# A change to a kernel

A Trainium2 kernel in raw Bass. Each change is traced through the code before it is run; then its result is given, and at the end why.

## The inputs

From the reference program:

~~~python
kernel_name = 'mk_adaln_ffn_d2_seqx_r8_31f2a5'
~~~

The reference program's inputs, by name, type and shape:

~~~text
x: float32 [4, 256, 256]
fside_BxSxS_0: float32 [4, 256, 256]
cond_512: float32 [4, 64]
L0_cond_w: float32 [256]
L0_cond_u: float32 [256]
L0_ffn_ln_w: float32 [256]
L0_ffn_ff_ln_w: float32 [256]
L0_ffn_wq: float32 [256, 2048]
L0_ffn_wk: float32 [256, 512]
L0_ffn_wv: float32 [256, 512]
L0_ffn_wo: float32 [2048, 256]
L0_ffn_gate_w: float32 [256, 8]
L0_ffn_w1: float32 [8, 256, 896]
L0_ffn_w3: float32 [8, 256, 896]
L0_ffn_w2: float32 [8, 896, 256]
L1_cond_w: float32 [256]
L1_cond_u: float32 [256]
L1_ffn_w_gate: float32 [704, 256]
L1_ffn_w_up: float32 [704, 256]
L1_ffn_w_down: float32 [256, 704]
L1_ffn_up_reorder_index: int32 [256]
L1_ffn_down_reorder_index: int32 [704]
~~~

## The kernel

This version passes the check below. Parts that the changes do not touch are left out, as marked.

~~~python
import numpy as np
import concourse.bass as bass
from concourse import mybir
from contextlib import ExitStack
F32 = mybir.dt.float32
F16 = mybir.dt.float16
I32 = mybir.dt.int32
U32 = mybir.dt.uint32
ALU = mybir.AluOpType
ACT = mybir.ActivationFunctionType
AX = mybir.AxisListType
P = 128
B, S, D = 4, 256, 256
TT = S // P
NT = B * TT
C = D // P
# ... lines 17 to 20 left out
MT = 2 * B * S // P + NE - 1
# ... lines 22 to 31 left out
PAIR = 2 * S
# ... lines 33 to 41 left out
def constants():
    pos = np.arange(S, dtype=np.float32)
# ... lines 44 to 49 left out
    before = (np.arange(P)[:, None] < np.arange(P)[None, :]).astype(np.float32)
# ... lines 51 to 56 left out
def build(nc, t, out):
    ctx = ExitStack()
    with ctx:
        def sb(name, shape, dt=F32):
            return ctx.enter_context(nc.sbuf_tensor(name, shape, dt))
        def sem(name):
            return ctx.enter_context(nc.semaphore(name))
        def cut(region, offset, count, dt=F32):
            v = region[:, offset:offset + count]
            return v if dt == F32 else v.bitcast(dt)
        CN = P + BLK + P + P + NE + MT + P + NT + 2 * S
        con = sb("con", [P, CN])
        ident = con[:, 0:P]
        mask = con[:, P:P + BLK]
        before = con[:, P + BLK:2 * P + BLK]
# ... lines 72 to 79 left out
        rope_cos = con[:, o:o + S]
        rope_sin = con[:, o + S:o + 2 * S]
# ... lines 82 to 105 left out
        cond_buf = (recurrence_buffers(10240), recurrence_buffers(6912))
# ... lines 107 to 136 left out
        tf = sb("tf", [P, 6, B])
        dec = sb("dec", [P, 2, 2, C])
        decay = sb("decay", [P, 2, C, B])
# ... lines 140 to 155 left out
                  for region in (x_in.rearrange("p b n -> p (b n)"), w_up)]
        wmax = sb("wmax", [P, NI])
        winv = sb("winv", [P, NI])
        wscale = sb("wscale", [P, 3, NI])
        didx = sb("didx", [IQ, NI], I32)
        pb2 = ctx.enter_context(nc.psum_tensor("pb2", [P, 2, 512], F32))
        pb = [pb2[:, i, :] for i in range(2)]
        sc2 = ctx.enter_context(nc.psum_tensor("sc2", [P, 2, 512], F32))
        pt2 = ctx.enter_context(nc.psum_tensor("pt2", [P, 2, 512], F32))
        po = ctx.enter_context(nc.psum_tensor("po", [P, 512], F32))
        pw = ctx.enter_context(nc.psum_tensor("pw", [P, 512], F32))
        rt = sb("rt", [P, 14, NT * NE])
        prefix = sb("prefix", [P, 4, NT * NE // 2 + (NT + 1) * NE])
        sums_from = NT * NE // 2
        lg, M1, M2, MK, prod2, pos, prod = (rt[:, k, :] for k in range(7))
        m8 = rt[:, 7, :]
        i8 = rt[:, 8, :].bitcast(U32)
        car = prefix[:, 3, sums_from:]
        idf = rt[:, 11, 0:2 * NT]
        gts = rt[:, 12, :].rearrange("p (k n) -> p k n", n=NT)
        ex8 = rt[:, 13, :].rearrange("p (k n) -> p k n", n=NE)
        exi = sb("exi", [P, 2, NE], I32)
        slotf = sb("slotf", [P, 2, NT])
        sloti = sb("sloti", [P, 2, NT], I32)
        cmp = sb("cmp", [P, MT * NE])
        tmap = sb("tmap", [P, 1, MT])
        tmi = sb("tmi", [1, MT], I32)
        endi = sb("endi", [1, NE], I32)
        identb = sb("identb", [P, P], F16)
        zeros = sb("zeros", [P, P], F16)
        rs = sb("rs", [P, 10, NT])
        place = sb("place", [P, 2, 2 * NT], I32)
        placef = sb("placef", [P, 2, 2 * NT])
        row_ids = sb("row_ids", [P, MT], I32)
        h2_dram = nc.dram_tensor("h2_dram", (NT * P, D), F32).ap()
        scale_dram = nc.dram_tensor("scale_dram", (2 * INTER + D,), F32).ap()
        ys_dram = nc.dram_tensor("ys_dram", (SLOTS, D), F32).ap()
# ... lines 193 to 199 stand in the diff
            "av_done ohi_done olo_done zeros_ready wo_step wo_done x1a_done "
            "ssq2_ready rstd2_ready h2_ready h2T_done h2T_copied gate_tile d_ready ge_ready mk_ready rank_done tmap_ready "
            "cmp_ready hot_ready ids_done ids_ready identb_ready "
            "rq_ready rqT_done rq_copied ratio1_copied wscale_ready xsum_ready "
            "w_ready xT_done xT_copied upa_done upb_done silu_a_done silu_b_done inner_a_done inner_b_done "
            "hT_done hT_copied hTlo_done w2hi_done w2lo_done down_done y_copied "
            "x1_ready sgx_ready qx_ready qxT_done qxT_copied gatep_done upp_done gate_ready inner_ready "
            "inv_ready scaled_ready fold_ready fold_high fold_low xinv_ready xout_ready xscaled_ready qt_ready qtT_done qtT_copied dn_done yo_read yo_ready").split()
        s = {n: sem(n) for n in names}
        s_f = [sem(f"f_in{b}") for b in range(B)]
        s_x = [sem(f"x_in{b}") for b in range(B)]
        s_w = [sem(f"w_in{k}") for k in range(RING)]
        s_xs = [sem(f"xs_in{k}") for k in range(4)]
        s_y = [sem(f"y_out{k}") for k in range(2)]
        s_g = [sem(f"gather_in{k}") for k in range(len(GROUPS))]
        s_o = [sem(f"out_out{k}") for k in range(2)]
        block = ctx.enter_context(nc.Block())
        def tokens(a, b):
            return a[b].rearrange("(i p) d -> p i d", p=P)
        def load_expert(eng, e):
            base = (e % RING) * WEXP
            n = C * FF
            eng.dma_start(wreg[:, base:base + n].rearrange("p (c n) -> p c n", c=C),
                          t["L0_ffn_w1"][e].rearrange("(c p) n -> p c n", p=P)).then_inc(s_w[e % RING], 16)
            eng.dma_start(wreg[:, base + n:base + 2 * n].rearrange("p (c n) -> p c n", c=C),
                          t["L0_ffn_w3"][e].rearrange("(c p) n -> p c n", p=P)).then_inc(s_w[e % RING], 16)
            eng.dma_start(wreg[:, base + 2 * n:base + WEXP].rearrange("p (c n) -> p c n", c=FC),
                          t["L0_ffn_w2"][e].rearrange("(c p) n -> p c n", p=P)).then_inc(s_w[e % RING], 16)
        def shifted_keys(engine, U, l, b):
            for c in range(C):
                last = engine.tensor_scalar(U[:, 1, c * S:(c + 1) * S], fT[:, b, c * S:(c + 1) * S], wu[:, 2 * l + 1, c:c + 1], 30.0,
                                            ALU.add, ALU.min)
            last.then_inc(s["ku_ready"], 1)
        @block.sync
        def _(sp):
            sp.dma_start(ident, t["consts"][:, 0:P]).then_inc(s["ident_in"], 16)
            sp.dma_start(cond[:, :, :], t["cond_512"].rearrange("(a b) n -> a b n", a=1).to_broadcast([P, B, 64]))\
                .then_inc(s["par_in"], 16)
            with nc.allow_non_contiguous_dma(reason="short vectors, one element a partition"):
                for k, n in enumerate(("L0_cond_w", "L0_cond_u", "L1_cond_w", "L1_cond_u")):
# ... lines 240 to 245 left out
            sp.dma_start(ffln[:, :], t["L0_ffn_ff_ln_w"].rearrange("(a n) -> a n", a=1).to_broadcast([P, D]))\
# ... lines 247 to 290 left out
                      19: piece(down, 1, 0), 22: piece(ratio, 3, 1)}
            return x_slot, y_slot
        wo_banks = (pb[1], pw)
        def query_bank(u):
            return pb[u % 2] if u < LAG else pb[0]
        def within(u, lag):
            return lag <= u < QU + lag
        @block.tensor
        def _(pe):
            pe.wait_ge(s["ident_in"], 16)
            for b in range(B):
                pe.wait_ge(s_f[b], 16)
                if b >= 2:
                    pe.wait_ge(s["fT_copied"], b - 1)
                for c in range(C):
                    for i in range(TT):
                        last = nc.tensor.transpose(pb[b % 2][:, c * S + i * P:c * S + (i + 1) * P],
                                                   f_tok[:, b, i, c * P:(c + 1) * P], ident)
                last.then_inc(s["fT_done"], 1)
            def keep_clock(bank, count):
                for _ in range(count):
                    nc.tensor.matmul(bank.rearrange("p (a n) -> p a n", a=4), zeros[:, :],
                                     zeros.rearrange("p (a n) -> p a n", a=1).to_broadcast([P, 4, P]), start=True, stop=True)
            def ratio_transposes(n):
                pe.wait_ge(s["ratT_ready"], n + 1)
                if n >= 2:
                    pe.wait_ge(s["x0_ready"], n - 1)
                for i in range(TT):
                    for c in range(C):
                        last = nc.tensor.transpose(sc2[:, n % 2, i * D + c * P:i * D + (c + 1) * P],
                                                   cond_buf[0][4][:, c * S + i * P:c * S + (i + 1) * P], ident)
                last.then_inc(s["rat_done"], 1)
            def hidden_transposes(b):
                pe.wait_ge(s["xn_ready"], b + 1)
                if b >= 2:
                    pe.wait_ge(s["hlo_done"], b - 1)
                for c in range(C):
                    for i in range(TT):
# ... lines 329 to 337 stand in the diff
                    last = nc.tensor.matmul(bank, w(a), m(b), start=first and k == 0, stop=final and k == 2)
                return last
            def proj(n, bank, col, pair):
                for c in range(C):
                    last = split_products(bank[:, :], lambda a: qkv16[:, a, c, col:col + HD],
                                          lambda a: hT[:, a, c, pair * PAIR:(pair + 1) * PAIR], c == 0, c == C - 1)
                last.then_inc(s["proj_done"], 1)
            pe.wait_ge(s["zeros_ready"], 2)
            keep_clock(po[:, :], 12)
            pe.wait_ge(s["con_in"], 16)
            pe.wait_ge(s["norm_in"], 48)
            pe.wait_ge(s["hlo_done"], B)
            pe.wait_ge(s["hi_done"], B)
            pe.wait_ge(s["qkvhi_done"], 1)
            pe.wait_ge(s["qkvlo_done"], 1)
            pe.wait_ge(s["fT_copied"], B)
            for n in range(KU):
                if n >= 2:
                    pe.wait_ge(s["swap_done"], n - 1)
                proj(n, pb[n % 2], H * HD + (n % KVH) * HD, n // KVH)
                if n >= 2:
                    pe.wait_ge(s["vlo_done"], n - 1)
                for c in range(C):
                    last = split_products((po, pw)[n % 2][:, :], lambda a: hT[:, a, c, n * P:(n + 1) * P],
                                          lambda a: qkv16[:, a, c, (H + KVH) * HD:QKV], c == 0, c == C - 1)
                last.then_inc(s["v_done"], 1)
            pe.wait_ge(s["qkvlo_done"], 2)
            def scores(u, buf):
                pe.wait_ge(s["radd_done"], KU + u + 1)
                if u >= 1:
                    pe.wait_ge(s["max_done"], u)
                kv, pair = (u % H) // (H // KVH), u // H
                for b in range(2):
                    for qb in range(2):
                        o, w = (0, P) if qb == 0 else (P, 2 * P)
                        last = nc.tensor.matmul(sc2[:, b, o:o + w], qr[:, buf, b * S + qb * P:b * S + (qb + 1) * P],
                                                kT[:, kv, pair * PAIR + b * S:pair * PAIR + b * S + w],
                                                start=True, stop=True)
                last.then_inc(s["score_done"], 1)
            def prob_transposes(u, buf):
# ... lines 378 to 380 left out
                for b in range(2):
                    for k in range(3):
                        last = nc.tensor.transpose(pt2[:, b, k * P:(k + 1) * P], pr[:, buf, b, k * P:(k + 1) * P], ident)
                last.then_inc(s["pT_done"], 1)
            def weighted_values(u, buf):
# ... lines 386 to 389 left out
                for b in range(2):
                    for kb in range(2):
                        o, w = (0, S) if kb == 0 else (2 * P, P)
                        last = split_products(po[:, b * S + kb * P:b * S + kb * P + w],
# ... lines 394 to 396 left out
            def route_transposes(i):
# ... lines 398 to 402 left out
                for c in range(C):
                    last = nc.tensor.transpose(pb[i % 2][:, c * P:(c + 1) * P], h2[:, i, c * P:(c + 1) * P], ident)
# ... lines 405 to 428 left out
            def step(u, parity):
# ... lines 430 to 434 left out
                if u in (1, 2):
                    keep_clock(pw[:, :], 4)
# ... lines 437 to 444 left out
            pe.wait_ge(s["zeros_ready"], 2)
# ... lines 446 to 455 left out
            for k in range(2 * NT):
                if k % NT == 0:
                    pe.wait_ge(s["hot_ready"], k // NT + 1)
                last = nc.tensor.matmul(pw[:, 0:MT], hot_place[:, k, :], hot_tile[:, k, :], start=k == 0, stop=k == 2 * NT - 1)
            last.then_inc(s["ids_done"], 1)
            keep_clock(pt2[:, 1, :], 12)
            def ratio_piece(b, i, bank):
                pe.wait_ge(s["ratT_ready"], B + b + 1)
                for c in range(C):
                    last = nc.tensor.transpose(bank[:, D + c * P:D + (c + 1) * P],
                                               cond_buf[1][4][:, c * S + i * P:c * S + (i + 1) * P], ident)
                if i == TT - 1:
                    last.then_inc(s["rat_done"], 1)
# ... lines 469 to 483 left out
            def x_transposes(n, k, piece=None):
# ... lines 485 to 489 left out
                for c in range(C):
                    last = nc.tensor.transpose(po[:, c * P:(c + 1) * P], xs[k][:, c * P:(c + 1) * P], ident)
                last.then_inc(s["xT_done"], 1)
            def up(n, parity, base, part):
                lo, w = (0, FA) if part == 0 else (FA, FB)
                for m in range(2):
                    bank = (pb[m] if part == 0 else sc2[:, m])[:, 0:w]
# ... lines 497 to 499 left out
                last.then_inc(s["upa_done" if part == 0 else "upb_done"], 1)
            def h_transposes(n):
# ... lines 502 to 504 left out
                for c in range(FC):
                    last = nc.tensor.transpose(pt2[:, c // 4, c % 4 * P:(c % 4 + 1) * P], hh[:, c * P:(c + 1) * P], ident)
                last.then_inc(s["hT_done"], 1)
            def down(n, parity, piece=None):
# ... lines 509 to 512 left out
                if piece:
                    piece(pw)
                for c in range(FC):
                    last = split_products(pw[:, 0:D], lambda a: hhT[:, a, c, :], lambda a: w2s[parity][a][:, c, :], c == 0, c == FC - 1)
# ... lines 517 to 545 left out
            def quantised_transposes(i):
                group = [g for g, (first, count) in enumerate(GROUPS) if first <= i < first + count][0]
# ... lines 548 to 555 left out
            def first_products(i, m):
                for k in range(2):
                    bank = (sc2[:, k] if m == 0 else pb[k])[:, 0:IH]
# ... lines 559 to 583 left out
            def down_quantised(i):
# ... lines 585 to 589 left out
                for c in range(NI):
                    last = nc.tensor.matmul(pw[:, 0:D], qtT[i % 2][0:IQ, c, :], q1d[0:IQ, c, :], start=c == 0, stop=c == NI - 1)
# ... lines 592 to 597 left out
            keep_clock(pt2[:, 1, :], 10)
# ... lines 599 to 604 left out
            keep_clock(pt2[:, 1, :], 10)
            inner_transposes(0)
            keep_clock(pt2[:, 1, :], 16)
# ... lines 608 to 611 left out
            for i in range(3, NT):
# ... lines 613 to 618 left out
                keep_clock(pt2[:, 1, :], 2)
            inner_transposes(NT - 2)
            down_quantised(NT - 3)
            keep_clock(pt2[:, 1, :], 3)
            down_quantised(NT - 2)
            inner_transposes(NT - 1)
            keep_clock(pt2[:, 1, :], 4)
            down_quantised(NT - 1)
        @block.scalar
        def _(act):
            links = [0]
            def link(ins):
                links[0] += 1
                ins.then_inc(s["act_link"], 1)
                act.wait_ge(s["act_link"], links[0])
            for b in range(B):
                act.dma_start(f_tok[:, b], tokens(t["fside_BxSxS_0"], b)).then_inc(s_f[b], 16)
            def copy_fT(b):
                act.wait_ge(s["fT_done"], b + 1)
                nc.scalar.copy(fT[:, b, :], pb[b % 2][:, :]).then_inc(s["fT_copied"], 1)
            def exponential_of_keys(n, parity, bufs):
                E = bufs[0][:, parity]
                first = bufs is cond_buf[0]
                act.wait_ge(s["kmin_ready" if first else "ku_ready"], n + 1)
                nc.scalar.activation(E[:, 1, :], E[:, 1, :], ACT.Exp).then_inc(s["ek_ready"], 1)
            def exponential_of_sums(n, parity, bufs):
                U = bufs[1][:, parity]
                act.wait_ge(s["ku_ready"], n + 1)
                nc.scalar.activation(U[:, 1, :], U[:, 1, :], ACT.Exp).then_inc(s["uexp_ready"], 1)
# ... lines 648 to 651 left out
            exponential_of_keys(0, 0, cond_buf[0])
            copy_fT(1)
            act.wait_ge(s["tfsum"], 1)
            nc.scalar.activation(tf[:, 1, :], tf[:, 0, :], ACT.Exp, scale=-1.0).then_inc(s["tf_exp"], 1)
            link(nc.scalar.activation(dec[:, 0, :, :], wu[:, 0:4:2, :], ACT.Exp))
            nc.scalar.activation(dec[:, 1, :, :], dec[:, 0, :, :], ACT.Exp, scale=-1.0).then_inc(s["dec_exp"], 1)
            exponential_of_sums(0, 0, cond_buf[0])
            copy_fT(2)
            copy_fT(3)
            exponentials_of_batch(1, 1, cond_buf[0])
            for b in range(B):
                act.wait_ge(s_x[b], 16)
                nc.scalar.activation(sg[:, b, :], x_in[:, b, :], ACT.Sigmoid).then_inc(s["sg_exp"], 1)
            def split_high():
                act.wait_ge(s["qkv_in"], 48)
                for c in range(C):
                    for q in range(2):
                        nc.scalar.activation(qkv16[:, 0, c, 0:20 * HD].rearrange("p (h q i) -> p h q i", q=2, i=HD // 2)[:, :, q, :],
                                             stage[:, c, q:20 * HD:2].rearrange("p (h i) -> p h i", i=HD // 2), ACT.Copy, scale=WS)
                nc.scalar.activation(qkv16[:, 0, :, 20 * HD:], stage[:, :, 20 * HD:], ACT.Copy, scale=WS).then_inc(s["qkvhi_done"], 1)
            def squares(b):
                act.wait_ge(s["x0_ready"], b + 1)
                for i in range(TT):
                    last = nc.scalar.activation(t1[:, b % 2, i * D:(i + 1) * D], x0[:, b * TT + i, :], ACT.Square,
                                                accum_out=ssq[:, 0, b * TT + i:b * TT + i + 1])
                last.then_inc(s["ssq_ready"], 1)
            def normalise_rows(b):
                act.wait_ge(s["rstd_ready"], b + 1)
                if b >= 1:
                    act.wait_ge(s["hTp_done"], b)
                for i in range(TT):
                    k = b * TT + i
                    last = nc.scalar.activation(xn[:, i * D:(i + 1) * D], x0[:, k, :], ACT.Copy, scale=ssq[:, 2, k:k + 1])
                last.then_inc(s["xn_ready"], 1)
            def hidden_high(b):
                act.wait_ge(s["hTp_done"], b + 1)
                for c in range(C):
                    last = nc.scalar.activation(hT[:, 0, c, b * S:(b + 1) * S], pt2[:, b % 2, c * S:(c + 1) * S],
                                                ACT.Copy, scale=wln[:, c:c + 1])
                last.then_inc(s["hi_done"], 1)
            act.wait_ge(s["norm_in"], 48)
            for b in range(B):
                squares(b)
                if b >= 1:
                    hidden_high(b - 1)
                normalise_rows(b)
                if b + 2 < B:
                    exponentials_of_batch(b + 2, b % 2, cond_buf[0])
                if b == 1:
                    split_high()
            hidden_high(B - 1)
            HH = HD // 2
            def swap_halves(n, bank, parity):
                act.wait_ge(s["rope_done"], n + 1)
                if n >= 2:
                    act.wait_ge(s["radd_done"], n - 1)
                nc.scalar.copy(t2[0:HH, parity, :], bank[HH:HD, :])
                nc.scalar.copy(t2[HH:HD, parity, :], bank[0:HH, :]).then_inc(s["swap_done"], 1)
            def exponentials(u, parity):
                act.wait_ge(s["max_done"], u + 1)
                for b in range(2):
                    for qb in range(2):
                        o, w = (0, P) if qb == 0 else (P, 2 * P)
                        k = 2 * b + qb
                        last = nc.scalar.activation(pr[:, parity, b, o:o + w], pr[:, parity, b, o:o + w], ACT.Exp,
                                                    bias=mx[:, parity, k:k + 1], scale=-1.0,
                                                    accum_out=sums[:, parity, 0, k:k + 1])
                last.then_inc(s["exp_done"], 1)
            def pT_high(u, parity):
                act.wait_ge(s["pT_done"], u + 1)
                if u >= 2:
                    act.wait_ge(s["av_done"], u - 1)
                nc.scalar.copy(pT[:, parity, 0], pt2[:, :, 0:BLK]).then_inc(s["pThi_done"], 1)
            def o_high(u):
                act.wait_ge(s["av_done"], u + 1)
                if u >= 2:
                    act.wait_ge(s["wo_step"], u - 1)
                nc.scalar.copy(oT[:, u % 2, 0, :], po[:, :]).then_inc(s["ohi_done"], 1)
            for n in range(KU):
                swap_halves(n, pb[n % 2], n % 2)
                act.wait_ge(s["v_done"], n + 1)
                nc.scalar.copy(v16[:, 0, n, :], (po, pw)[n % 2][:, :]).then_inc(s["vhi_done"], 1)
            def wo_high(u):
                hs = slice(u * 4, u * 4 + 4)
                act.wait_ge(s["wo_in"], 16)
# ... lines 737 to 755 left out
            def copy_h2T(i):
# ... lines 757 to 759 left out
                nc.scalar.copy(h2T[:, i % 2, :], pb[i % 2][:, 0:D]).then_inc(s["h2T_copied"], 1)
# ... lines 761 to 809 left out
            for n in range(MT + 1):
                parity = n % 2
                if n in exponentials_at:
                    b = exponentials_at[n]
                    exponentials_of_batch(B + b, b % 2, cond_buf[1])
                if n < MT:
# ... lines 816 to 818 left out
                    nc.scalar.activation(silu_out[:, 0:FA], pb[0][:, :], ACT.Silu).then_inc(s["silu_a_done"], 1)
# ... lines 820 to 834 left out
                if n >= 1:
                    act.wait_ge(s["down_done"], n + 1)
                    if n in y_slot:
                        y_slot[n](pw)
                    act.wait_ge(s_y[1 - parity], 16 * ((n + 1) // 2))
                    nc.scalar.activation(ysb[:, 1 - parity, :], pw[:, 0:D], ACT.Copy, scale=1.0 / WS).then_inc(s["y_copied"], 1)
# ... lines 841 to 863 left out
            def gate_of_tile(i):
                act.wait_ge(s["gatep_done"], i + 1)
                group = [g for g, (first, count) in enumerate(GROUPS) if first <= i < first + count][0]
# ... lines 867 to 897 left out
            nc.scalar.activation(tf[:, 1, 0:1], ident[:, 0:1], ACT.Silu)
# ... lines 899 to 903 left out
            scaled_inner(2)
            copy_qxT(4)
            copy_qtT(1)
            scaled_input(4)
            for j in range(2, NT):
                if j + 1 < NT:
                    scaled_inner(j + 1)
                if j + 2 < NT:
                    gate_of_tile(j + 2)
                if j + 3 < NT:
                    copy_qxT(j + 3)
                copy_qtT(j)
        @block.vector
        def _(dve):
            links = [0]
            V = nc.vector
            def link(ins):
                links[0] += 1
                ins.then_inc(s["dve_link"], 1)
                dve.wait_ge(s["dve_link"], links[0])
            def clamp_keys(b):
                dve.wait_ge(s["fT_copied"], b + 1)
                if b >= 2:
                    dve.wait_ge(s["u_used"], b - 1)
                V.tensor_scalar(cond_buf[0][0][:, b % 2, 1, :], fT[:, b, :], 30.0, None, ALU.min).then_inc(s["kmin_ready"], 1)
            clamp_keys(0)
            dve.wait_ge(s["par_in"], 16 * 5)
            shifted_keys(V, cond_buf[0][1][:, 0], 0, 0)
            V.tensor_reduce(out=tf[:, 0, :], in_=cond[:, :, :], axis=AX.X, op=ALU.add).then_inc(s["tfsum"], 1)
            dve.wait_ge(s["tf_exp"], 1)
            link(V.tensor_scalar(tf[:, 2, :], tf[:, 1, :], 1.0, None, ALU.add))
            link(V.reciprocal(tf[:, 3, :], tf[:, 2, :]))
            V.tensor_scalar(tf[:, 4, :], tf[:, 3, :], 0.5, 0.5, ALU.mult, ALU.add)
            link(V.tensor_scalar(tf[:, 5, :], tf[:, 3, :], 0.2, 0.8, ALU.mult, ALU.add))
            dve.wait_ge(s["dec_exp"], 1)
            for l in range(2):
                for c in range(C):
# ... lines 941 to 970 stand in the diff
                V.tensor_tensor(x0[:, TT * b:TT * (b + 1), :].rearrange("p i n -> p (i n)"), sc2[:, b % 2, :], sg[:, b, :], ALU.mult)\
                    .then_inc(s["x0_ready"], 1)
            def hidden_low(b):
                dve.wait_ge(s["hi_done"], b + 1)
                if b == 0:
                    dve.wait_ge(s["norm_in"], 48)
                for c in range(C):
                    last = V.scalar_tensor_tensor(hT[:, 1, c, b * S:(b + 1) * S], pt2[:, b % 2, c * S:(c + 1) * S], wln[:, c:c + 1],
# ... lines 979 to 991 stand in the diff
                if w == 2:
                    return stage[:, c, h0 * HD + q:h1 * HD:2].rearrange("p (h i) -> p h i", i=HD // 2)
                return qkv16[:, w, c, h0 * HD:h1 * HD].rearrange("p (h q i) -> p h q i", q=2, i=HD // 2)[:, :, q, :]
            def low_lanes(c, q, h0, h1):
                return V.scalar_tensor_tensor(lanes(1, c, q, h0, h1), lanes(2, c, q, h0, h1), WS, lanes(0, c, q, h0, h1),
                                              ALU.mult, ALU.subtract)
            for c in range(C):
                for q in range(2):
                    low_lanes(c, q, H, H + KVH)
            V.scalar_tensor_tensor(qkv16[:, 1, :, (H + KVH) * HD:], stage[:, :, (H + KVH) * HD:], WS, qkv16[:, 0, :, (H + KVH) * HD:],
                                   ALU.mult, ALU.subtract).then_inc(s["qkvlo_done"], 1)
            hidden_low(B - 1)
            def rope(n, bank, parity):
                dve.wait_ge(s["proj_done"], n + 1)
                if n >= 2:
                    dve.wait_ge(s["radd_done"], n - 1)
                V.tensor_tensor(t1[:, parity, :].rearrange("p (b n) -> p b n", b=2), bank[:, :].rearrange("p (b n) -> p b n", b=2),
                                rope_cos.rearrange("p (a n) -> p a n", a=1).to_broadcast([P, 2, S]), ALU.mult)\
                    .then_inc(s["rope_done"], 1)
            def batches_of(x):
                return x.rearrange("p (b n) -> p b n", b=2)
            def times_sin(n):
                dve.wait_ge(s["swap_done"], n + 1)
                V.tensor_tensor(batches_of(t2[:, n % 2, :]), batches_of(t2[:, n % 2, :]),
                                rope_sin.rearrange("p (a n) -> p a n", a=1).to_broadcast([P, 2, S]), ALU.mult).then_inc(s["sin_done"], 1)
            def v_low(i):
                dve.wait_ge(s["vhi_done"], i + 1)
                V.tensor_tensor(v16[:, 1, i, :], (po, pw)[i % 2][:, :], v16[:, 0, i, :], ALU.subtract).then_inc(s["vlo_done"], 1)
            for n in range(KU + 1):
                if n < KU:
                    rope(n, pb[n % 2], n % 2)
                if n >= 1:
                    times_sin(n - 1)
                    v_low(n - 1)
                if n < 2 * C:
                    last = low_lanes(n // 2, n % 2, 0, H)
                    if n == 2 * C - 1:
                        last.then_inc(s["qkvlo_done"], 1)
            def normalise(u, parity):
                dve.wait_ge(s["exp_done"], u + 1)
                V.reciprocal(sums[:, parity, 1, :], sums[:, parity, 0, :]).then_inc(s["recip_done"], 1)
                dve.wait_ge(s["recip_done"], u + 1)
                inverse = sums[:, parity, 1, :].rearrange("p (b q) -> p b q", b=2)
                for qb in range(2):
                    o, w = (0, P) if qb == 0 else (P, 2 * P)
                    last = V.tensor_tensor(pr[:, parity, :, o:o + w], pr[:, parity, :, o:o + w],
                                           inverse[:, :, qb:qb + 1].to_broadcast([P, 2, w]), ALU.mult)
                last.then_inc(s["norm_done"], 1)
            def row_max(u, parity):
# ... lines 1041 to 1044 left out
                for b in range(2):
                    for qb in range(2):
                        o, w = (0, P) if qb == 0 else (P, 2 * P)
                        k = 2 * b + qb
                        last = V.tensor_tensor_reduce(out=pr[:, parity, b, o:o + w], in0=sc2[:, b, o:o + w], in1=mask[:, o:o + w],
                                                      scale=-SCALE, scalar=3e38, op0=ALU.add, op1=ALU.min,
# ... lines 1051 to 1058 left out
            def residual(pair, k):
                dve.wait_ge(s["wo_done"], pair + 1)
                rows = x0[:, 4 * pair + 2 * k:4 * pair + 2 * k + 2, :].rearrange("p i n -> p (i n)")
                V.scalar_tensor_tensor(rows, wo_banks[k][:, :], 1.0 / (WS * WS), rows, ALU.mult, ALU.add).then_inc(s["x1a_done"], 1)
            def wo_low(u):
                hs = slice(u * 4, u * 4 + 4)
# ... lines 1065 to 1105 left out
            iota = iota_e.rearrange("p (a e) -> p a e", a=1).to_broadcast([P, NT, NE])
            link(V.tensor_copy(idfv, i8.rearrange("p (i e) -> p i e", e=NE)[:, :, 0:2]))
            V.tensor_tensor(te(M1), iota, idfv[:, :, 0:1].to_broadcast([P, NT, NE]), ALU.is_equal)
            V.tensor_tensor(te(M2), iota, idfv[:, :, 1:2].to_broadcast([P, NT, NE]), ALU.is_equal)
            link(V.tensor_tensor(gts[:, :, 0], m8v[:, :, 1], m8v[:, :, 0], ALU.subtract))
            V.tensor_tensor(MK, M1, M2, ALU.add).then_inc(s["mk_ready"], 1)
            dve.sem_inc(s["d_ready"], 1)
            dve.wait_ge(s["ge_ready"], 1)
            link(V.tensor_scalar(gts[:, :, 2], gts[:, :, 1], 1.0, None, ALU.add))
            link(V.reciprocal(gts[:, :, 3], gts[:, :, 2]))
# ... lines 1116 to 1118 left out
            dve.wait_ge(s["zeros_ready"], 2)
            dve.wait_ge(s["rank_done"], 1)
            link(V.tensor_copy(prefix[:, 0, sums_from + NE:], po[:, 256:256 + NT * NE]))
            for k in range(3):
                src = prefix[:, k]
                link(V.tensor_tensor(before_by(prefix[:, k + 1], 0), before_by(src, 0), before_by(src, NE << k), ALU.add))
            V.tensor_tensor(pos, po[:, 128:128 + NT * NE], car[:, 0:NT * NE], ALU.add)
            link(V.tensor_scalar(exi[:, 0, :], car[:, NT * NE:], float(P - 1), None, ALU.add))
            link(V.tensor_scalar(exi[:, 1, :], exi[:, 0, :], 7, None, ALU.logical_shift_right))
            link(V.tensor_copy(ex8[:, 1, :], exi[:, 1, :]))
            link(V.tensor_tensor_scan(out=ex8[:, 2, :], data0=ones[:, 0:NE], data1=ex8[:, 1, :], initial=0.0, op0=ALU.mult, op1=ALU.add))
            link(V.tensor_tensor(ex8[:, 3, :], ex8[:, 2, :], ex8[:, 1, :], ALU.subtract))
            link(V.tensor_scalar(ex8[:, 4, :], ex8[:, 3, :], float(P), None, ALU.mult))
            link(V.tensor_tensor(te(pos), te(pos), ex8[:, 4:5, :].to_broadcast([P, NT, NE]), ALU.add))
            V.tensor_tensor(prod, pos, M1, ALU.mult)
            link(V.tensor_tensor(prod2, pos, M2, ALU.mult))
            V.tensor_reduce(out=slotf[:, 0, :], in_=te(prod), axis=AX.X, op=ALU.add)
            link(V.tensor_reduce(out=slotf[:, 1, :], in_=te(prod2), axis=AX.X, op=ALU.add))
# ... lines 1137 to 1139 left out
            V.tensor_tensor(cmpv, ex8[:, 2:3, :].to_broadcast([P, MT, NE]),
                            iota_t.rearrange("p (t a) -> p t a", a=1).to_broadcast([P, MT, NE]), ALU.is_le).then_inc(s["cmp_ready"], 1)
# ... lines 1142 to 1148 left out
            V.tensor_reduce(out=tmap[:, 0, :], in_=cmpv, axis=AX.X, op=ALU.add).then_inc(s["cmp_ready"], 1)
            dve.wait_ge(s["dve_link"], links[0])
            def over(x, n):
                return x.rearrange("p (k a) -> p k a", a=1).to_broadcast([P, x.shape[1], n])
            link(V.tensor_tensor(hot_tile, iota_t.rearrange("p (a n) -> p a n", a=1).to_broadcast([P, 2 * NT, MT]),
# ... lines 1154 to 1158 left out
            V.tensor_scalar(endi[0:1, :], ex8[0:1, 2, :], 1.0, None, ALU.add)
            for k in range(2):
                V.tensor_tensor(hot_place[:, k * NT:(k + 1) * NT], iota_p.rearrange("p (a n) -> p a n", a=1).to_broadcast([P, NT, P]),
                                over(placef[:, 1, k * NT:(k + 1) * NT], P), ALU.is_equal).then_inc(s["hot_ready"], 1)
            dve.wait_ge(s["ids_done"], 1)
            V.tensor_copy(row_ids[:, :], pw[:, 0:MT]).then_inc(s["ids_ready"], 1)
            V.tensor_copy(identb[:, :], ident).then_inc(s["identb_ready"], 1)
            dve.wait_ge(s["identb_ready"], 1)
            dve.sem_inc(s["tmap_ready"], 1)
            def round_e4m3(link, dst, v, g):
                link(V.tensor_scalar(g.bitcast(I32), v.bitcast(I32), 0x7F800000, None, ALU.bitwise_and))
                link(V.tensor_scalar(g, g, FP8_LEAST, MAGIC, ALU.max, ALU.mult))
                link(V.tensor_tensor(v, v, g, ALU.add))
                return V.tensor_tensor(dst, v, g, ALU.subtract)
            def recurrence_pieces(b):
                E2, U2, fwd, bwd, rat = cond_buf[1]
                n, parity = B + b, b % 2
                def channel_scans(c):
                    a = decay[:, 1, c, b:b + 1].to_broadcast([P, S])
                    for k in range(2):
                        src = E2[:, parity, k, c * S:(c + 1) * S]
                        V.tensor_tensor_scan(out=fwd[:, k, c * S:(c + 1) * S], data0=a, data1=src, initial=0.0,
                                             op0=ALU.mult, op1=ALU.add)
                        last = V.tensor_tensor_scan(out=bwd[:, k, c * S:(c + 1) * S][:, ::-1], data0=a, data1=src[:, ::-1],
                                                    initial=0.0, op0=ALU.mult, op1=ALU.add)
                    return last
                def first_scans():
                    dve.wait_ge(s["u_ready"], n + 1)
                    if b >= 1:
                        dve.wait_ge(s["ratT_ready"], n)
# ... lines 1189 to 1191 left out
                def add():
                    link(V.tensor_tensor(fwd[:, :, :], fwd[:, :, :], bwd[:, :, :], ALU.add))
                    V.tensor_tensor(fwd[:, :, :], fwd[:, :, :], U2[:, parity], ALU.add).then_inc(s["u_used"], 1)
                    dve.wait_ge(s["u_used"], n + 1)
                    link(V.tensor_scalar(fwd[:, 1, :], fwd[:, 1, :], 1e-8, None, ALU.max))
                def invert(c):
                    return V.reciprocal(bwd[:, 1, c * S:(c + 1) * S], fwd[:, 1, c * S:(c + 1) * S])
                def divide():
                    link(invert(1))
                    dve.wait_ge(s["rat_done"], n)
                    V.scalar_tensor_tensor(rat, fwd[:, 0, :], tf[:, 5, b:b + 1], bwd[:, 1, :], ALU.mult, ALU.mult)\
                        .then_inc(s["ratT_ready"], 1)
                return [first_scans, second_scans, add, lambda: invert(0), divide]
            def weight_pieces(m):
# ... lines 1206 to 1210 left out
                def scale():
                    dve.wait_ge(s["rows_in"], 32 * NI + 16 if down else (m + 1) * (16 * NI))
                    link(V.tensor_reduce(out=wm, in_=r3, axis=AX.X, op=ALU.max, apply_absolute_value=True))
                    link(V.reciprocal(wi, wm))
                    V.tensor_scalar(wscale[0:q, m, 0:k], wm, 1.0 / FP8_MAX, None, ALU.mult).then_inc(s["wscale_ready"], 1)
                    link(V.tensor_scalar(wi, wi, FP8_MAX, None, ALU.mult))
                def divide():
                    link(V.tensor_tensor(r3, r3, wi.rearrange("p (k a) -> p k a", a=1).to_broadcast([q, k, n]), ALU.mult))
# ... lines 1219 to 1221 left out
                def round_up():
                    link(V.tensor_tensor(r, r, g, ALU.add))
# ... lines 1224 to 1228 left out
            def silu(n, part):
                lo, hi = (0, FA) if part == 0 else (FA, FF)
                b = pb[1][:, 0:FA] if part == 0 else sc2[:, 1, 0:FB]
                done = s["inner_a_done" if part == 0 else "inner_b_done"]
                dve.wait_ge(s["silu_a_done" if part == 0 else "silu_b_done"], n + 1)
                if part == 0 and (not isinstance(n, int) or n >= 1):
# ... lines 1235 to 1272 left out
            def combine(g):
                first, count = GROUPS[g]
                dve.wait_ge(s_g[g], 32 * count)
                for k in range(2):
                    for i in range(first, first + count):
                        last = V.scalar_tensor_tensor(x1[:, i, :], y12[:, k, i, :], gts[:, i, 3 + k:4 + k], x1[:, i, :], ALU.mult, ALU.add)
# ... lines 1279 to 1281 left out
            def scale_of_rows(at, value, i, n, done):
# ... lines 1283 to 1285 left out
                link(V.reciprocal(inverse, out))
                V.tensor_scalar(raised, inverse, 2.0 ** 20, None, ALU.mult).then_inc(done, 1)
            def nearest_e4m3(dst, v, raised, g):
                link(V.tensor_scalar(g.bitcast(I32), raised.bitcast(I32), 0x7F800000, 0x00400000, ALU.bitwise_and, ALU.bitwise_or))
                link(V.scalar_tensor_tensor(v, g, FP8_LEAST * MAGIC, v, ALU.max, ALU.add))
# ... lines 1291 to 1321 left out
            def output_rows(i):
# ... lines 1323 to 1326 left out
                V.scalar_tensor_tensor(yo[:, k, :], pw[:, 0:D], rs[:, 7, i:i + 1], srow[:, 2 * INTER:], ALU.mult, ALU.mult)\
# ... lines 1328 to 1359 left out
        def _(pool):
            G = nc.gpsimd
            links = [0]
            def link(ins):
                links[0] += 1
                ins.then_inc(s["pool_link"], 1)
                pool.wait_ge(s["pool_link"], links[0])
            G.memset(zeros[:, :], 0.0).then_inc(s["zeros_ready"], 1)
            G.memset(prefix[:, :, :], 0.0).then_inc(s["zeros_ready"], 1)
            link(G.memset(nhalf[:, :], -0.5))
            def rstd(first, count, done):
                link(G.tensor_scalar(ssq[:, 1, first:first + count], ssq[:, 0, first:first + count], 1.0 / D, EPS, ALU.mult, ALU.add))
                G.tensor_tensor(ssq[:, 2, first:first + count], ssq[:, 1, first:first + count], nhalf[:, 0:count], ALU.pow).then_inc(done, 1)
            def recurrence_inputs(l, b):
                n = l * B + b
                E, U = cond_buf[l][0][:, b % 2], cond_buf[l][1][:, b % 2]
                if l == 0:
                    pool.wait_ge(s["fT_copied"], b + 1)
                if n >= 2:
                    pool.wait_ge(s["u_used"], n - 1)
                if l == 0:
                    pool.wait_ge(s["ek_ready"], b + 1)
                    G.tensor_tensor(E[:, 0, :], E[:, 1, :], fT[:, b, :], ALU.mult).then_inc(s["e_ready"], 1)
                else:
                    G.tensor_scalar(E[:, 1, :], fT[:, b, :], 30.0, None, ALU.min)
                if n >= 1:
                    if n == 1:
                        pool.wait_ge(s["ku_ready"], 1)
                    shifted_keys(G, U, l, b)
                pool.wait_ge(s["uexp_ready"], n + 1)
                if l == 1:
                    G.tensor_tensor(E[:, 0, :], E[:, 1, :], fT[:, b, :], ALU.mult)
                link(G.tensor_tensor(U[:, 0, :], U[:, 1, :], fT[:, b, :], ALU.mult))
                G.tensor_tensor(U, U, E, ALU.subtract).then_inc(s["u_ready"], 1)
# ... lines 1394 to 1399 left out
            def rotated(n, parity, dst):
                pool.wait_ge(s["sin_done"], n + 1)
                G.tensor_tensor(dst, t1[:, parity, :], t2[:, parity, :], ALU.add).then_inc(s["radd_done"], 1)
            def rope_sum(n, parity):
                pool.wait_ge(s["swap_done"], n + 1)
                G.tensor_tensor(t2[:, parity, :].rearrange("p (b n) -> p b n", b=2), t2[:, parity, :].rearrange("p (b n) -> p b n", b=2),
                                rope_sin.rearrange("p (a n) -> p a n", a=1).to_broadcast([P, 2, S]), ALU.mult).then_inc(s["sin_done"], 1)
# ... lines 1407 to 1460 left out
            def load_scales(lo, hi):
                G.dma_start(srow[:, lo:hi], scale_dram[lo:hi].rearrange("(a n) -> a n", a=1).to_broadcast([P, hi - lo]))\
                    .then_inc(s["scale_in"], 16)
            def fold_scales(m):
                G.tensor_tensor(fold[m], q1w[:, m], srow[:, m * INTER:(m + 1) * INTER].rearrange("p (a n) -> p a n", a=1)
                                .to_broadcast([P, C, INTER]), ALU.mult).then_inc(s["fold_ready"], 1)
# ... lines 1467 to 1469 left out
            for b in range(B):
                last = G.tensor_tensor(x0[:, TT * b:TT * (b + 1), :].rearrange("p i n -> p (i n)"),
                                       x0[:, TT * b:TT * (b + 1), :].rearrange("p i n -> p (i n)"), x_in[:, b, :], ALU.add)
# ... lines 1473 to 1484 left out
            pool.wait_ge(s["u_used"], 2 * B)
# ... lines 1486 to 1493 left out
            def add_input(i):
                pool.wait_ge(s["yo_read"], i + 1)
                G.tensor_tensor(yo[:, i % 2, :], yo[:, i % 2, :], x1[:, i, :], ALU.add).then_inc(s["yo_ready"], 1)
# ... lines 1497 to 1503 left out
def kernel(**inputs):
# ... lines 1505 to 1513 left out
    out = nc.dram_tensor("out_dram", (B, S, D), F32, kind="ExternalOutput").ap()
    build(nc, t, out)
    return run(nc, [arrays], core_ids=[0]).results[0]["out_dram"]
~~~

## The check

Each version is built for the chip and then run in the instruction-level simulator with its race detector on. The run must end, and the outputs must be finite and agree with the reference within bounds. A version can fail by a data race, a semaphore race, a deadlock, NaN or inf, wrong values, a read of memory that it has not written, or a refusal by the build. The simulator fills memory that was never written with NaN and refuses most reads of bytes that still belong to an earlier tile.

## Change 1, to the kernel above

~~~diff
--- before.py
+++ after.py
@@ -193,7 +193,7 @@
         names = (
             "ident_in con_in par_in norm_in qkv_in wo_in didx_in rows_in h2_out scale_out scale_in "
             "act_link dve_link pool_link dve_paused "
-            "fT_done fT_copied kmin_ready ek_ready e_ready tfsum tf_exp dec_exp sg_exp ku_ready uexp_ready u_ready u_used "
+            "scans_done sum_done sum_read fT_done fT_copied kmin_ready ek_ready e_ready tfsum tf_exp dec_exp sg_exp ku_ready uexp_ready u_ready u_used "
             "ratT_ready rat_done x0_ready ssq_ready rstd_ready xn_ready hTp_done hi_done hlo_done "
             "qkvhi_done qkvlo_done wohi_done wolo_done proj_done rope_done swap_done sin_done radd_done v_done vhi_done vlo_done "
             "score_done max_done exp_done recip_done norm_done pT_done pThi_done pTlo_done "
@@ -329,9 +329,28 @@
                         last = nc.tensor.transpose(pt2[:, b % 2, c * S + i * P:c * S + (i + 1) * P],
                                                    xn[:, i * D + c * P:i * D + (c + 1) * P], ident)
                 last.then_inc(s["hTp_done"], 1)
+            def recurrence_sums(b, c):
+                E2, U2, fwd, bwd, rat = cond_buf[0]
+                pe.wait_ge(s["scans_done"], 2 * b + c + 1)
+                pe.wait_ge(s["u_ready"], b + 1)
+                if b >= 1:
+                    pe.wait_ge(s["ratT_ready" if c else "sum_read"], b)
+                for k, part in enumerate((fwd, bwd, U2[:, b % 2])):
+                    last = nc.tensor.matmul(pb[c].rearrange("p (k n) -> p k n", k=2), ident, part[:, :, c * S:(c + 1) * S],
+                                            start=k == 0, stop=k == 2)
+                last.then_inc(s["u_used" if c else "sum_done"], 1)
+            pe.wait_ge(s["zeros_ready"], 2)
+            pe.wait_ge(s["fT_copied"], B)
             for b in range(B):
+                recurrence_sums(b, 0)
+                if b >= 1:
+                    hidden_transposes(b - 1)
+                keep_clock(pw[:, :], 4)
+                recurrence_sums(b, 1)
+                keep_clock(pw[:, :], 4)
                 ratio_transposes(b)
-                hidden_transposes(b)
+                keep_clock(pw[:, :], 4)
+            hidden_transposes(B - 1)
             def split_products(bank, w, m, first=True, final=True):
                 order = ((0, 0), (0, 1), (1, 0))
                 for k, (a, b) in enumerate(order):
@@ -941,30 +960,26 @@
                     last = V.tensor_scalar(decay[:, l, c, :], tf[:, 4, :], dec[:, 1, l, c:c + 1], None, ALU.mult)
             link(last)
             clamp_keys(1)
-            def scans(E, fwd, bwd, decay_of):
-                for c in range(C):
-                    a = decay_of(c).to_broadcast([P, S])
-                    for k in range(2):
-                        src = E[:, k, c * S:(c + 1) * S]
-                        V.tensor_tensor_scan(out=fwd[:, k, c * S:(c + 1) * S], data0=a, data1=src, initial=0.0,
-                                             op0=ALU.mult, op1=ALU.add)
-                        last = V.tensor_tensor_scan(out=bwd[:, k, c * S:(c + 1) * S][:, ::-1], data0=a, data1=src[:, ::-1],
-                                                    initial=0.0, op0=ALU.mult, op1=ALU.add)
-                return last
-            def mixing_ratio(b):
+            def scans(b, c):
                 E2, U2, fwd, bwd, rat = cond_buf[0]
-                dve.wait_ge(s["e_ready"], b + 1)
-                link(scans(E2[:, b % 2], fwd, bwd, lambda c: decay[:, 0, c, b:b + 1]))
-                link(V.tensor_tensor(fwd[:, :, :], fwd[:, :, :], bwd[:, :, :], ALU.add))
-                dve.wait_ge(s["u_ready"], b + 1)
-                V.tensor_tensor(fwd[:, :, :], fwd[:, :, :], U2[:, b % 2], ALU.add).then_inc(s["u_used"], 1)
-                dve.wait_ge(s["u_used"], b + 1)
-                link(V.tensor_scalar(fwd[:, 1, :], fwd[:, 1, :], 1e-8, None, ALU.max))
-                link(V.reciprocal(bwd[:, 1, :], fwd[:, 1, :]))
-                if b >= 1:
-                    dve.wait_ge(s["rat_done"], b)
-                V.scalar_tensor_tensor(rat, fwd[:, 0, :], tf[:, 5, b:b + 1], bwd[:, 1, :], ALU.mult, ALU.mult)\
-                    .then_inc(s["ratT_ready"], 1)
+                if c == 0:
+                    dve.wait_ge(s["e_ready"], b + 1)
+                a = decay[:, 0, c, b:b + 1].to_broadcast([P, S])
+                for k in range(2):
+                    src = E2[:, b % 2, k, c * S:(c + 1) * S]
+                    V.tensor_tensor_scan(out=fwd[:, k, c * S:(c + 1) * S], data0=a, data1=src, initial=0.0,
+                                         op0=ALU.mult, op1=ALU.add)
+                    last = V.tensor_tensor_scan(out=bwd[:, k, c * S:(c + 1) * S][:, ::-1], data0=a, data1=src[:, ::-1],
+                                                initial=0.0, op0=ALU.mult, op1=ALU.add)
+                last.then_inc(s["scans_done"], 1)
+            def mixing_ratio(b, c):
+                E2, U2, fwd, bwd, rat = cond_buf[0]
+                columns = slice(c * S, (c + 1) * S)
+                dve.wait_ge(s["u_used" if c else "sum_done"], b + 1)
+                link(V.tensor_scalar(fwd[:, 1, columns], pb[c][:, S:2 * S], 1e-8, None, ALU.max))
+                link(V.reciprocal(bwd[:, 1, columns], fwd[:, 1, columns]))
+                V.scalar_tensor_tensor(rat[:, columns], pb[c][:, 0:S], tf[:, 5, b:b + 1], bwd[:, 1, columns], ALU.mult, ALU.mult)\
+                    .then_inc(s["ratT_ready" if c else "sum_read"], 1)
             def first_input(b):
                 dve.wait_ge(s["sg_exp"], b + 1)
                 dve.wait_ge(s["rat_done"], b + 1)
@@ -979,13 +994,15 @@
                                                   hT[:, 0, c, b * S:(b + 1) * S], ALU.mult, ALU.subtract)
                 last.then_inc(s["hlo_done"], 1)
             for b in range(B):
-                mixing_ratio(b)
+                for c in range(C):
+                    scans(b, c)
+                if b >= 1:
+                    hidden_low(b - 1)
+                for c in range(C):
+                    mixing_ratio(b, c)
                 if b + 2 < B:
                     clamp_keys(b + 2)
-                if b >= 2:
-                    hidden_low(b - 2)
                 first_input(b)
-            hidden_low(B - 2)
             dve.wait_ge(s["con_in"], 16)
             dve.wait_ge(s["qkvhi_done"], 1)
             def lanes(w, c, q, h0, h1):
~~~

### Trace

1. The diff, hunk by hunk.
- Names: adds the semaphores `scans_done`, `sum_done`, `sum_read`.
- PE: adds `recurrence_sums(b, c)`, three fp32 matmuls into `pb[c]` with `ident` stationary and `fwd`, `bwd`, `U2` moving. It adds waits for `zeros_ready` 2 and `fT_copied` B, plus `keep_clock(pw, 4)` calls. It reorders the loop so that `hidden_transposes(b - 1)` follows `recurrence_sums(b, 0)`.
- DVE, functions: `scans(b, c)` and `mixing_ratio(b, c)` work per column half. The two additions leave DVE. `u_used` for layer 0 is now incremented by PE.
- DVE, loop: the order is scans(b,0), scans(b,1), `hidden_low(b - 1)`, mixing_ratio(b,0), mixing_ratio(b,1), `clamp_keys(b + 2)`, `first_input(b)`. The old `hidden_low(b - 2)` and trailing `hidden_low(B - 2)` go; the later `hidden_low(B - 1)` stays.
- No ACT or Pool line is altered.

2. Are the new matmuls legal? `pb[c]` is 512 fp32, one 2 KiB bank, viewed as `[P, 2, 256]`. The moving slice `part[:, :, c * S:(c + 1) * S]` is 128 x 2 x 256, 512 columns. Both stationary and moving operands are fp32 in SBUF. The group has `start=k == 0` and `stop=k == 2`, and the three instructions are adjacent on PE, so no other group in that bank clears the bits midway. The Trainium skill's PSUM page states that a first matmul clears the written bits of its bank and that later ones add where the bit is set, so the result is fwd + bwd + U2. The shapes agree.

3. Does `pb[c]` still hold fT data? The transposes put fT into `pb[b % 2]`, and ACT copies it out. `pe.wait_ge(s["fT_copied"], B)` with B = 4 precedes the first sum, so all four copies have ended. `zeros` is written by Pool before `zeros_ready` reaches 2, so the `keep_clock` operand is written too. `ident` was awaited at the head of PE.

4. Who orders the sums against the DVE buffers?
- b=0: scans(0,0) gives `scans_done` 1 and scans(0,1) gives 2. PE waits for 1, then 2, and for `u_ready` 1. The increment is on the last of four scans in one DVE queue, whose datapath order is FIFO.
- DVE waits for `sum_done` 1 before reading `pb[0]`, and for `u_used` 1 before `pb[1]`.
- The clamp writes `fwd[:, 1, 0:256]` while PE may be summing columns 256 to 511, which are disjoint bytes.
- b=1: scans(1,0) overwrites `fwd` after mixing_ratio(0,1) has waited for `u_used` 1, by which time both sums of batch 0 have been read.
- PE rewrites `pb[0]` only after `sum_read` 1, and `pb[1]` only after `ratT_ready` 1. Both increments sit on the final reader of the bank. The reuse is ordered.

5. The removed block carried `dve.wait_ge(s["rat_done"], b)` before writing `rat`. Is `rat` now overwritten too early? For b=1, `first_input(0)` has already run `dve.wait_ge(s["rat_done"], 1)` earlier in the same DVE stream, so the transposes of batch 0 finished reading. The final multiply takes `pb[c][:, 0:S]` from PSUM and `bwd` from SBUF, one PSUM tensor, within the VectorE limit. Nothing is lost there.

6. `u_used` changes engine. Values 1 to 4 come from PE after the sums of c=1, in PE order. Layer 1 increments come from DVE, which has by then waited for 4. Pool's `u_used` n-1 wait for n=2 needs 1, met by PE at b=0; `clamp_keys(2)` needs the same. Each increment follows the reads of `U2`, and `E2` was read by the scans that PE awaited.

7. Now the moved `hidden_low`. Can DVE reach `first_input(1)`? DVE at b=1 runs scans(1,0), scans(1,1), then `hidden_low(0)`, whose first line is `dve.wait_ge(s["hi_done"], b + 1)`, so `hi_done` must be 1. In the printed code that semaphore is incremented only by `last.then_inc(s["hi_done"], 1)` in ACT's `hidden_high`.

8. When does ACT issue `hidden_high(0)`? The unchanged loop is `squares(b)`, then `if b >= 1: hidden_high(b - 1)`, then `normalise_rows(b)`.
- ACT b=0: `squares(0)` waits for `x0_ready` 1; `normalise_rows(0)` gives `xn_ready` 1; `exponentials_of_batch(2, 0)` follows.
- ACT b=1: `squares(1)` comes first, with `act.wait_ge(s["x0_ready"], b + 1)`, that is 2. `hidden_high(0)` stands behind it.
- `x0_ready` is incremented once per `first_input` call: `first_input(0)` gives 1 and `first_input(1)` gives 2.

9. Following the chain: DVE needs `hi_done` 1 to get past `hidden_low(0)`. That needs ACT past `squares(1)`, which needs `x0_ready` 2. That comes from `first_input(1)`, which on DVE stands after `hidden_low(0)` and both mixing_ratio(1, c) calls. The circle has two engines and no outside source. Each engine handles its waits in program order, so neither can step over its own.

10. Could any earlier arrangement have closed it? In the former order, `hidden_low(0)` was issued at b=2, after `first_input(1)`, so `x0_ready` was 2 and ACT could run `hidden_high(0)`. The lag of two matched ACT's `squares(b)` before `hidden_high(b - 1)`. The lag is now one on DVE while ACT keeps its order. The full bodies of `squares`, `hidden_high` and `first_input` are printed and show no second increment.

11. PE at that moment: `hidden_transposes(0)` needs `xn_ready` 1, which ACT supplied, so `hTp_done` is 1. `recurrence_sums(1, 1)` needs `scans_done` 4 and `ratT_ready` 1, both present given Pool's inputs. `ratio_transposes(1)` then waits for `ratT_ready` 2, which mixing_ratio(1,1) never gives. PE supplies neither missing increment.

12. Weighing: the new bank traffic and the handover of `u_used` are each ordered by printed waits, and the clamp beside the running sum touches disjoint bytes. The cycle at b=1 between `hidden_low(0)` on DVE and `squares(1)` on ACT holds on every schedule, and no fault ahead of it was found in batch 0. The forecast is that the run stops in the second batch, with DVE waiting on `hi_done` and ACT on `x0_ready`.

Verdict before the run: it deadlocks (chance of passing: 3 in 100).

### Result

The version deadlocked.

~~~text
DeadlockException: Deadlock detected!
simulate(): machine quiescent with 29 timeline(s) still parked — deadlock:
  core 0 I-280: parked on SemWait { wait: SyncWait { sync_type: semaphore, id: 131, ant_name: Some("ratT_ready"), wait_mode: sem_ge_imm, wait_value: Some(2), wait_reg: None }, receive_overhead_ns: 29 }
  core 0 I-5190: parked on SemWait { wait: SyncWait { sync_type: semaphore, id: 133, ant_name: Some("x0_ready"), wait_mode: sem_ge_imm, wait_value: Some(2), wait_reg: None }, receive_overhead_ns: 8 }
[cut]
~~~

## Trying a fix

Step 9 found this fault. The message's `x0_ready` 2 is ACT's `squares(1)`; `ratT_ready` 2 is PE's `ratio_transposes(1)`, a victim; the rest is cut. The repair must put `hidden_high(b - 1)` ahead of `squares(b)`. Swapping on ACT keeps the change's DVE order.

~~~diff
--- before.py
+++ after.py
@@ -711,7 +711,7 @@
             act.wait_ge(s["norm_in"], 48)
             for b in range(B):
-                squares(b)
                 if b >= 1:
                     hidden_high(b - 1)
+                squares(b)
                 normalise_rows(b)
                 if b + 2 < B:
~~~

`hidden_high(b - 1)` now needs only `hTp_done` b, which PE gives after `recurrence_sums(b, 0)`; that sum needs `scans(b, 0)`, Pool's inputs and `sum_read` b, none of them behind `squares(b)`. So `hi_done` b arrives, DVE reaches `first_input(b)`, and `squares(b)` follows. No count or buffer changes. The remaining risk is Pool's left-out order around `rstd`, or a race in batches 1 to 3 that the stop hid; the printed waits cover the reuse of `fwd`, `pb`, `pt2` and `rat`. Chance of passing: 88 in 100.

The patched version passed the check.

The pass confirms that the swap cures the deadlock and that the checker found no second fault; the patched version was not run on a chip. The forecast's view of Pool's inputs rests on left-out lines. Nothing of the change is given up: on DVE `first_input(b)` already stands behind `hidden_low(b - 1)`, so `squares(b)` could not start sooner. Calling `hidden_low(b - 1)` after `first_input(b)` would also break the circle, giving up the change's order, so the swap is not the only repair, as the word "must" above has it.

## Why change 1 failed

The deciding rule is that a wait blocks everything behind it in its engine's stream. Before the change DVE called `hidden_low` two batches late, after the `first_input` call that ACT's order depended on. The Trainium skill's page on hangs lists unsatisfiable semaphore waits as a cause of hangs, so a chip would hang too (not run).

The trace in hindsight. The forecast was right. Steps 7 to 9 decided it, and step 10 gives the former lag of two correctly. Step 11's account of PE agrees with the message. The lines printed from the message do not show DVE's wait on `hi_done`; that half of the circle rests on the code and on the pass of the swap. Step 11 also rests on Pool's inputs, whose `rstd` and `recurrence_inputs` calls are left out, and step 8 passes over the left-out body of `exponentials_of_batch`. The patched version keeps the bank sums, the `rat` rewrite and the moved `u_used` of steps 2 to 6, so those doubts are settled for the simulator alone.

To carry over. When a change shortens the lag of one engine's consumer in a software-pipelined loop, replay the producer engine's loop for the first lagged trip, and check that no wait ahead of the producer needs a later output of that same consumer engine.
